# A change to a kernel

A Trainium2 kernel in raw Bass. Each change is traced through the code before it is run; then its result is given, and at the end why.

## The inputs

From the reference program:

~~~python
kernel_name = 'mk_gnn_preln_d4_gnn_r8_42e41d'
~~~

The reference program's inputs, by name, type and shape:

~~~text
x: float32 [6250, 128]
src: int32 [106250]
dst: int32 [106250]
edge_type_8: int32 [106250]
edge_weight: float32 [106250]
node_type_4: int32 [6250]
L0_gnn_W1: float32 [128, 128]
L0_gnn_b1: float32 [128]
L0_gnn_W2: float32 [128, 128]
L0_gnn_b2: float32 [128]
L1_gnn_W_Q: float32 [4, 128, 128]
L1_gnn_W_K: float32 [4, 128, 128]
L1_gnn_W_V: float32 [4, 128, 128]
L1_gnn_W_edge: float32 [8, 128, 128]
L1_gnn_mu: float32 [8]
L2_gnn_weight: float32 [128, 128]
L2_gnn_bias: float32 [128]
L3_gnn_Wh: float32 [128, 128]
L3_gnn_Wt: float32 [128, 128]
L3_gnn_We: float32 [128, 128]
L3_gnn_attn_p: float32 [8, 16]
L3_gnn_g_head: float32 [8, 16]
L3_gnn_g_tail: float32 [8, 16]
L3_gnn_ln1_g: float32 [128]
L3_gnn_ln1_b: float32 [128]
L3_gnn_ln2_g: float32 [128]
L3_gnn_ln2_b: float32 [128]
L3_gnn_W1: float32 [512, 128]
L3_gnn_b1: float32 [512]
L3_gnn_W2: float32 [128, 512]
L3_gnn_b2: float32 [128]
~~~

## The kernel

This version passes the check below. Parts that the changes do not touch are left out, as marked.

~~~python
from contextlib import ExitStack
import concourse.bass as bass
from concourse import mybir
from concourse.alu_op_type import AluOpType as ALU
F32, I32, BF16 = mybir.dt.float32, mybir.dt.int32, mybir.dt.bfloat16
ACT = mybir.ActivationFunctionType
AX = mybir.AxisListType
P = 128
N_NODES, N_EDGES = 6250, 106250
F = 128
HEADS, DH = 8, 16
NTYPES, ETYPES = 4, 8
FF = 4 * F
HOPS, ALPHA, EPS = 5, 0.15, 1e-5
NB = -(-N_NODES // P)
NPAD = NB * P
NWIN = NPAD + P
PAD_NODE = N_NODES
# ... lines 19 to 23 left out
TURNS = NT // TURN
# ... lines 25 to 30 left out
NTURNS = NB // BG
BW = BG * P
# ... lines 33 to 35 left out
LAPS = 3
# ... lines 37 to 52 left out
def hold(engine, env, semaphore, value):
    engine.wait_ge(semaphore, value)
    engine.sem_inc(env.held, 1)
def onehot_group(nc, env, out, first_tile, columns):
    return nc.vector.tensor_tensor(
        out, columns.unsqueeze(1).to_broadcast([P, GT, P]),
        env.dloc[:, bass.ds(first_tile, GT)].unsqueeze(2).to_broadcast([P, GT, P]), ALU.is_equal)
def window_starts(nc, engine, env, turn, count=1, before=0):
    _, starts = nc.values_load_multi_w_load_instructions(
        env.starts[0:1, bass.ds(turn * TURN + GT - before, count * TURN)], engines=(engine,), min_val=0, max_val=N_NODES,
        skip_runtime_bounds_check_because="a destination is a node's number, and PAD_NODE is N_NODES")
    return starts
def turns(engine, count, body):
    with engine.Fori(0, count - 1) as turn:
        body(turn, False)
    body(count - 1, True)
def load_phase(nc, env):
    with ExitStack() as ctx:
# ... lines 71 to 73 left out
        def sem(name):
            return env.semaphore(name + tag)
        dst_tiles = sb("dst_tiles", [P, NT], I32)
        starts_all = sb("starts_all", [P, NT], I32)
        iota_i = sb("iota_i", [P, P], I32)
        etype = sb("etype", [P, NT], I32)
        src_lin = sb("src_lin", [P, NT], I32)
        kidx = sb("kidx", [P, NT], I32)
        ntype = sb("ntype", [P, NB], I32)
        vecs = sb("vecs", [P, 3, F])
        rowdst = sb("rowdst", [P, RB, P], I32)
        loaded, cleared, ident0, made = sem("loaded"), sem("cleared"), sem("ident0"), sem("made")
        kidx_made, kidx_stored = sem("kidx_made"), sem("kidx_stored")
        vec_done = sem("vec_done")
        zero_stored = sem("zero_stored")
        block = ctx.enter_context(nc.Block())
        I = env.ins
        loads = [
            (dst_tiles[:, :], I["dst_tiles"]),
            (starts_all[:, :], I["starts"].to_broadcast([P, NT])),
            (env.starts[0:1, GT:GT + NT], I["starts"]),
            (src_lin[:, :], I["src_groups"].rearrange("g p u -> (g p u)").rearrange("(a b) -> a b", a=P)),
            (etype[:, :], I["etype_groups"].rearrange("g p u -> (g p u)").rearrange("(a b) -> a b", a=P)),
            (ntype[:, :], I["ntype"]),
            (env.eweight[:, 0:NT], I["eweight"]),
            (env.X[:, :, :], I["x"].rearrange("(b p) f -> p b f", p=P)),
            (rowdst[:, :, :], I["dst_rows"]),
            (env.L0W1[:, :], I["L0_gnn_W1"]), (env.L0W2[:, :], I["L0_gnn_W2"]), (env.L2W[:, :], I["L2_WT"]),
            (env.W3[:, 0:F], I["L3_WhT"]), (env.W3[:, FG:FG + F], I["L3_WtT"]),
            (env.W3[:, 2 * FG:2 * FG + F], I["L3_WeT"]),
        ]
        loads += [(env.rows[:, n, :], I[name].unsqueeze(0).to_broadcast([P, F])) for n, name in enumerate(env.row_names)]
        loads += [(vecs[:, n, :], I[name].unsqueeze(0).to_broadcast([P, F]))
                  for n, name in enumerate(("L3_attn", "L3_ghead", "L3_gtail"))]
        @block.sync
        def _(sp):
            for out, in_ in loads:
                sp.dma_start(out, in_).then_inc(loaded, 16)
            sp.wait_ge(kidx_made, 1)
            sp.dma_start(env.kidx_groups.rearrange("g p u -> (g p u)").rearrange("(a b) -> a b", a=P),
                         kidx[:, :]).then_inc(kidx_stored, 16)
            sp.wait_ge(cleared, 2)
            sp.dma_start(env.Qtab[NPAD:NWIN, :], env.acc[:, 0:F]).then_inc(zero_stored, 16)
            sp.dma_start(env.Dtab[NPAD:NWIN, :], env.acc[:, 0:FG]).then_inc(zero_stored, 16)
            sp.wait_ge(kidx_stored, 16)
            sp.wait_ge(zero_stored, 32)
        @block.gpsimd
        def _(pool):
            pool.memset(env.ident[:, :], 0.0).then_inc(ident0, 1)
            pool.iota(iota_i[:, :], pattern=[[1, P]], base=0, channel_multiplier=0).then_inc(made, 1)
            pool.wait_ge(ident0, 1)
            pool.affine_select(out=env.ident[:, :], in_=env.ident[:, :], compare_op=ALU.not_equal, fill=1.0,
                               base=0, pattern=[[-1, P]], channel_multiplier=1).then_inc(made, 1)
        @block.vector
        def _(dve):
            V = nc.vector
            done = [0]
            def link(ins):
                done[0] += 1
                ins.then_inc(vec_done, 1)
                dve.wait_ge(vec_done, done[0])
            V.memset(env.starts[:, 0:GT], 0)
            V.memset(env.starts[:, GT + NT:], 0)
            V.memset(env.dloc[:, :], 0.0).then_inc(cleared, 1)
            V.memset(env.acc[:, :], 0.0).then_inc(cleared, 1)
            link(V.memset(env.eweight[:, NT:NTX], 0.0))
            dve.wait_ge(loaded, 16 * len(loads))
            dve.wait_ge(made, 2)
            V.tensor_copy(env.iota[:, :], iota_i[:, :])
            V.tensor_tensor(env.dloc[:, 0:NT], dst_tiles[:, :], starts_all[:, :], ALU.subtract)
            V.tensor_copy(env.rowdstf[:, :, :], rowdst[:, :, :])
            V.scalar_tensor_tensor(out=kidx[:, :], in0=src_lin[:, :], scalar=float(ETYPES), in1=etype[:, :],
                                   op0=ALU.mult, op1=ALU.add).then_inc(kidx_made, 1)
            for t in range(NTYPES):
                V.tensor_scalar(env.nmask[:, :, t], ntype[:, :], float(t), None, ALU.is_equal)
            tmp = env.acc[:, NWIN - 3 * F:NWIN]
            link(V.tensor_tensor(tmp[:, F:2 * F], env.W3[:, 0:F], vecs[:, 1, :], ALU.mult))
            link(V.tensor_tensor(tmp[:, 2 * F:3 * F], env.W3[:, FG:FG + F], vecs[:, 2, :], ALU.mult))
            V.tensor_reduce(env.W3[:, F:FG], tmp[:, F:2 * F].rearrange("p (h d) -> p h d", h=HEADS), AX.X, ALU.add)
            V.tensor_reduce(env.W3[:, FG + F:2 * FG], tmp[:, 2 * F:3 * F].rearrange("p (h d) -> p h d", h=HEADS),
                            AX.X, ALU.add)
            link(V.tensor_scalar(vecs[:, 0, :], vecs[:, 0, :], 1.0 / DH, None, ALU.mult))
            link(V.tensor_tensor(env.W3[:, FG:FG + F], env.W3[:, FG:FG + F], vecs[:, 0, :], ALU.mult))
# ... lines 157 to 166 stand in the diff
    if behind is not None:
        behind(0)
    with engine.Fori(1, MEALS - 1) as lap:
        for n in range(LAP):
            body(lap, n, False)
        if behind is not None:
            behind(lap)
    for lap in range(MEALS - 1, MEALS + 1):
        for n in range(LAP if lap < MEALS else REST):
            body(lap, n, lap == MEALS)
        if behind is not None:
            behind(lap)
def lone_tile(lap, n):
    if isinstance(lap, int) and lap == 0:
        return None
    return LONE_TURN.index(n) if n in LONE_TURN else None
def aggregate_phase(nc, env, table, scale, clear, flags=None):
    with ExitStack() as ctx:
        tag = env.tag(ctx)
        def sb(name, shape, dt=F32):
            return ctx.enter_context(nc.sbuf_tensor(name + tag, shape, dt))
        def sem(name):
            return env.semaphore(name + tag)
# ... lines 190 to 195 stand in the diff
        sums = ctx.enter_context(nc.psum_tensor("sums" + tag, [P, BANKS, GT, P], F32))
        iota_near = ctx.enter_context(nc.psum_tensor("iota_near" + tag, [P, P], F32))
        iota_copied, lines_loaded = sem("iota_copied"), sem("lines_loaded")
        idx_loaded = [sem(f"idx_loaded{i}") for i in range(2)]
        fetched = [sem(f"fetched{k}") for k in range(RING)]
        lone_fetched = [sem(f"lone_fetched{x}") for x in range(LONE)]
        built = [sem(f"built{k}") for k in range(RING)]
        scaled, summed, added = (sem(n) for n in ("scaled", "summed", "added"))
        if flags == "make":
            n_flags = RB * FLAGW
            open_, kept = env.SC[:, 0:n_flags], env.den[:, 0:n_flags]
            ends = env.SC[0:1, n_flags:n_flags + 2 * NTR].bitcast(I32).rearrange("p (s t) -> p s t", s=2)
            endsf = env.SC[0:1, n_flags + 2 * NTR:n_flags + 4 * NTR].rearrange("p (s t) -> p s t", s=2)
            cont = env.W[0:1, 6 * NTR:7 * NTR + 1]
            tile_open, tile_kept = env.W[0:1, 0:3 * NTR], env.W[0:1, 3 * NTR:6 * NTR]
            sides, sidesf, met = sb("sides", [P, RB, 2], I32), sb("sidesf", [P, RB, 2]), sb("met", [P, RB, 2])
            sides_loaded, chain, open_made, kept_made, flags_stored = (sem(x) for x in (
                "sides_loaded", "chain", "open_made", "kept_made", "flags_stored"))
        full, whole = 16 * GT, 16 * P
        lap_full = LAP * full - 16 * LONE
        def fetched_by(lap, n, k):
            if k < RING - 1:
                return (lap * LAP + n) * full + full
            if isinstance(lap, int) and lap == 0:
                return n * full + full
            part = sum(full - 16 if m in LONE_TURN else full for m in range(n + 1))
            return lap * lap_full + (LAP * full - lap_full + part)
        def consumed(lap, x):
            return lap * LAP * RING + LONE_TURN[x] * RING + RING + RING
# ... lines 225 to 234 stand in the diff
        def _(sp):
            for turn in range(2):
                sp.dma_start(idx[:, turn, :, :].rearrange("p k u -> p (k u)"), env.ins["src_turns"][turn]
                             ).then_inc(idx_loaded[turn], 16)
            for x in range(LONE):
                t = LAP * TURN + LONE_TURN[x] * TURN + TURN - 1
                count = len(range(t, NT, LAP * TURN))
                sp.dma_start(lines[0:1, x, 0:count, :], env.ins["src_lines"][:, t:t + (count - 1) * LAP * TURN + 1:LAP * TURN, :]
                             ).then_inc(lines_loaded, 16)
# ... lines 244 to 250 stand in the diff
                if not (rest and n >= REST - 2):
                    sp.wait_ge(summed, turn * RING + RING + RING)
                    sp.dma_start(idx[:, n % 2, :, :].rearrange("p k u -> p (k u)"),
                                 env.ins["src_turns"][bass.ds(turn + 2, 1), :, :].rearrange("a p u -> (a p) u")
                                 ).then_inc(idx_loaded[n % 2], 16)
                if rest:
                    return
                first_lap, last_lap = isinstance(lap, int) and lap == 0, isinstance(lap, int) and lap == MEALS - 1
                a, b = n * pace, (n + 1) * pace
                for i, (x, size) in enumerate(((2, P), (3, P), (4, SP_SHARE))):
                    first, end = max(a - i * P, 0), min(b - i * P, size)
                    if first < end and not (last_lap and LONE_TURN[x] >= REST):
                        if first == 0 and not first_lap:
                            sp.wait_ge(summed, consumed(lap, x))
                        for part in range(first, end, ROWS_AT_ONCE):
                            pick(sp, mybir.EngineType.SP, x, lap, part, min(end, part + ROWS_AT_ONCE))
            lap_turns(sp, body)
            if flags == "make":
                for kind, made, rows_, tiles in ((1, kept_made, kept, tile_kept), (0, open_made, open_, tile_open)):
                    sp.wait_ge(made, 1)
                    sp.dma_start(env.rowflags[kind].rearrange("(b p) w -> p b w", p=P),
                                 rows_.rearrange("p (b w) -> p b w", b=RB)).then_inc(flags_stored, 16)
                    sp.dma_start(env.tileflags[kind:kind + 1, :, :],
                                 tiles.rearrange("p (j t) -> p j t", j=3)).then_inc(flags_stored, 16)
# ... lines 275 to 286 stand in the diff
                        act.wait_ge(summed, consumed(lap, x))
                    for first in range(begin, P, ROWS_AT_ONCE):
                        pick(act, mybir.EngineType.Activation, x, lap, first, min(P, first + ROWS_AT_ONCE))
            lap_turns(act, lambda lap, n, rest: None, fetch)
        @block.gpsimd
        def _(pool):
            def body(lap, n, rest):
                turn = lap * LAP + n
                for k in range(RING):
                    hold(pool, env, summed, turn * RING + k + 1)
                    if k == 0:
                        hold(pool, env, idx_loaded[n % 2], lap * (LAP // 2 * 16) + (n // 2 * 16 + 16))
                    for u in range(GT):
                        if (k, u) == (RING - 1, GT - 1) and lone_tile(lap, n) is not None:
                            continue
                        nc.gpsimd.indirect_dma_start(
                            rows[:, k, u, :], None, table,
                            bass.IndirectOffsetOnAxis(ap=idx[:, n % 2, k, u:u + 1], axis=0)).then_inc(fetched[k], 16)
            lap_turns(pool, body)
        @block.tensor
        def _(pe):
            pe.sem_inc(summed, RING)
            def body(lap, n, rest):
                turn = lap * LAP + n
                for k in range(RING):
                    g = turn * RING + k
                    x = lone_tile(lap, n) if k == RING - 1 else None
                    pe.wait_ge(built[k], turn + 1)
                    pe.wait_ge(added, g * GT + GT)
                    if scale is not None:
                        pe.wait_ge(scaled, g + 1)
                    else:
                        pe.wait_ge(fetched[k], fetched_by(lap, n, k))
                        if x is not None:
                            pe.wait_ge(lone_fetched[x], lap * whole)
                    for u in range(GT):
                        lhsT = lone[:, x, :] if x is not None and u == GT - 1 else rows[:, k, u, :]
                        ins = nc.tensor.matmul(sums[:, k % BANKS, u, :], lhsT=lhsT, rhs=onehot[:, k, u, :],
                                               start=True, stop=True)
                    ins.then_inc(summed, 1)
            lap_turns(pe, body)
        @block.vector
        def _(dve):
            def build(g, k):
                onehot_group(nc, env, onehot[:, k, :, :], g * GT, iota_near[:, :]).then_inc(built[k], 1)
            def weighed(v, first_tile, count):
                if scale == "heads":
                    v = v.rearrange("p u (h d) -> p (u h) d", d=DH)
                    w = env.W[:, bass.ds(first_tile * HEADS, count * HEADS)]
                else:
                    w = env.eweight[:, bass.ds(first_tile, count)]
                return nc.vector.tensor_tensor(v, v, w.unsqueeze(2).to_broadcast([P, v.shape[1], v.shape[2]]), ALU.mult)
            def scale_rows(lap, n, k):
                if scale is None:
                    return
                t = ((lap * LAP + n) * RING + k) * GT
                x = lone_tile(lap, n) if k == RING - 1 else None
                count = GT if x is None else GT - 1
                dve.wait_ge(fetched[k], fetched_by(lap, n, k))
                ins = weighed(rows[:, k, 0:count, :], t, count)
                if x is not None:
                    dve.wait_ge(lone_fetched[x], lap * whole)
                    ins = weighed(lone[:, x:x + 1, :], t + count, 1)
                ins.then_inc(scaled, 1)
            def make_flags():
                V = nc.vector
                done = [0]
                def link(ins):
                    done[0] += 1
                    ins.then_inc(chain, 1)
                    dve.wait_ge(chain, done[0])
                kept_rows = kept.rearrange("p (b w) -> p b w", b=RB)
                d = env.rowdstf
                first, last = kept_rows[:, :, P + 1:2 * P + 1], kept_rows[:, :, 2 * P + 1:3 * P + 1]
                single = tile_kept[:, 2 * NTR:3 * NTR]
                V.memset(kept_rows[:, :, 0:1], 0.0)
                V.memset(kept_rows[:, :, P:P + 1], 0.0)
                V.memset(cont, 0.0)
                V.tensor_tensor(kept_rows[:, :, 1:P], d[:, :, 1:P], d[:, :, 0:P - 1], ALU.is_equal)
                V.tensor_tensor(first, d[:, :, :], d[:, :, 0:1].to_broadcast([P, RB, P]), ALU.is_equal)
                V.tensor_tensor(last, d[:, :, :], d[:, :, P - 1:P].to_broadcast([P, RB, P]), ALU.is_equal)
                dve.wait_ge(sides_loaded, 32)
                V.tensor_copy(endsf, ends)
                link(V.tensor_copy(sidesf[:, :, :], sides[:, :, :]))
                V.tensor_tensor(met[:, :, 0:1], sidesf[:, :, 0:1], d[:, :, 0:1], ALU.is_equal)
                V.tensor_tensor(cont[:, 1:NTR], endsf[:, 0, 1:NTR], endsf[:, 1, 0:NTR - 1], ALU.is_equal)
                V.tensor_tensor(single, endsf[:, 0, :], endsf[:, 1, :], ALU.is_equal)
                link(V.tensor_tensor(met[:, :, 1:2], sidesf[:, :, 1:2], d[:, :, P - 1:P], ALU.is_equal))
                V.tensor_tensor(first, first, met[:, :, 0:1].to_broadcast([P, RB, P]), ALU.mult)
                V.tensor_tensor(last, last, met[:, :, 1:2].to_broadcast([P, RB, P]), ALU.mult)
                V.tensor_tensor(tile_kept[:, 0:NTR], single, cont[:, 0:NTR], ALU.mult)
                link(V.tensor_tensor(tile_kept[:, NTR:2 * NTR], single, cont[:, 1:NTR + 1], ALU.mult))
                link(V.tensor_copy(single, cont[:, 0:NTR]))
                dve.sem_inc(kept_made, 1)
# ... lines 381 to 386 stand in the diff
            if clear:
                nc.vector.memset(env.acc[:, 0:NWIN], 0.0)
            nc.vector.memset(ready_mark[:, :], 0.0).then_inc(added, BANKS * GT)
            if flags == "make":
                make_flags()
            scale_rows(0, 0, 0)
            def body(lap, n, rest):
                turn = lap * LAP + n
                starts = window_starts(nc, mybir.EngineType.DVE, env, turn)
                last_turn = rest and n == REST - 1
                for k in range(RING):
                    g = turn * RING + k
                    if k < RING - 1:
                        scale_rows(lap, n, k + 1)
                    elif n < LAP - 1 and not last_turn:
                        scale_rows(lap, n + 1, 0)
                    elif not last_turn:
                        scale_rows(lap + 1, 0, 0)
                    dve.wait_ge(summed, g + RING + 1)
                    for u in range(GT):
                        dve.wait_ge(added, g * GT + u + BANKS * GT)
                        a = env.acc[:, bass.ds(starts[k * GT + u], P)]
                        nc.vector.tensor_tensor(a, a, sums[:, k % BANKS, u, :], ALU.add).then_inc(added, 1)
                    if not (last_turn and k >= RING - AHEAD):
                        build(g + AHEAD, (k + AHEAD) % RING)
            lap_turns(dve, body)
def attend_phase(nc, env, table, index_groups, windows, heads, width, floor, tiny, factor):
    with ExitStack() as ctx:
        tag = env.tag(ctx)
        def sb(name, shape, dt=F32):
            return ctx.enter_context(nc.sbuf_tensor(name + tag, shape, dt))
        def sem(name):
            return env.semaphore(name + tag)
        gated = width > F
        H, R = heads, TURN * heads
        SLOTS = LAPS * RING
        full = width + F
        rows = env.big[:, 0:SLOTS * GT * full].rearrange("p (k u f) -> p k u f", k=SLOTS, u=GT)
        onehot = sb("onehot", [P, SLOTS, GT, P])
        idx = sb("idx", [P, RING, GT], I32)
        win = sb("win", [P, RING, GT, width])
        spread = sb("spread", [P, 2, GT, P])
        score = sb("score", [P, TURN, H])
        gate = sb("gate", [P, TURN, H]) if gated else None
        max_flags, sum_flags = sb("max_flags", [R, FLAGW]), sb("sum_flags", [R, FLAGW])
        max_tiles, sum_tiles = sb("max_tiles", [H, 3, TURN]), sb("sum_tiles", [H, 3, TURN])
        floored = sb("floored", [R, P]) if floor is not None else None
        top, drop, ex = sb("top", [R, P]), sb("drop", [R, P]), sb("ex", [R, P])
        opened = sb("opened", [R, P]) if gated else None
        total, share = sb("total", [R, P]), sb("share", [R, P])
        at_ends, back_mine, carried = sb("at_ends", [R, 2, TURN]), sb("back_mine", [R, 2, TURN]), sb("carried", [R, 2])
        runs_max, runs_sum = sb("runs_max", [H, 2 * RUN]), sb("runs_sum", [H, 2 * RUN])
        new_top, fall, decay = sb("new_top", [H, 1]), sb("fall", [H, 1]), sb("decay", [H, 1])
        old_sum, new_sum, ratio = sb("old_sum", [H, 1]), sb("new_sum", [H, 1]), sb("ratio", [H, 1])
        score_row, fading = sb("score_row", [R, P]), sb("fading", [P, 1])
        of_tile, of_head = sb("of_tile", [R, TURN]), sb("of_head", [R, H])
        to_rows, to_features = sb("to_rows", [H, TURN, H]), sb("to_features", [H, H, F // H])
        ident_b = sb("ident_b", [P, P], BF16)
        wcol = sb("wcol", [P, TURN]) if not gated else None
        warmed = sb("warmed", [1, 2]) if gated else None
        flip = ctx.enter_context(nc.psum_tensor("flip" + tag, [P, GT, P], F32))
        stride = 2 * P if gated else P
        want = ctx.enter_context(nc.psum_tensor("want" + tag, [P, 2, GT, stride], F32))
        sums = ctx.enter_context(nc.psum_tensor("sums" + tag, [P, 2, GT, P], F32))
        small = ctx.enter_context(nc.psum_tensor("small" + tag, [P, 4 * P], F32))
        row_flags = env.headflags if gated else env.rowflags
        repeated = None if gated else sem("repeated")
        score_rows, gate_rows = small[0:R, 0:P], small[0:R, P:2 * P]
        weights = small[:, 2 * P:2 * P + R]
        ends = small[0:H, 3 * P:3 * P + 2 * TURN].rearrange("p (s t) -> p s t", s=2)
        back = small[0:R, 3 * P + 2 * TURN:3 * P + 4 * TURN].rearrange("p (s t) -> p s t", s=2)
        rescale = small[:, 3 * P + 4 * TURN:3 * P + 4 * TURN + 1]
        def view(runs):
            return runs[:, :].rearrange("p (s w) -> p s w", s=2)[:, :, 0:TURN]
        idx_loaded = [sem(f"idx_loaded{k}") for k in range(RING)]
        win_loaded = [sem(f"win_loaded{k}") for k in range(RING)]
        gathered = [sem(f"gathered{k}") for k in range(SLOTS)]
        max_loaded, sum_loaded = sem("max_loaded"), sem("sum_loaded")
        constants, built, flipped, spread_ready, wanted, multiplied, scored, scaled, summed, added, rescaled = (
            sem(n) for n in ("constants", "built", "flipped", "spread_ready", "wanted", "multiplied", "scored",
# ... lines 467 to 474 left out
        def every_turn(engine, body):
            step = 2 * LAPS
            first, last = LAPS, LAPS + (TURNS - LAPS) // step * step
            for T in range(-1, first):
                body(T, T % LAPS, T // LAPS)
            with engine.Fori(0, (last - first) // step) as it:
                for j in range(step):
                    body(it * step + first + j, j % LAPS, it * 2 + 1 + j // LAPS)
# ... lines 483 to 491 left out
        def _(sp):
            def load_flags(kind, c, flags, tiles, loaded):
                sp.dma_start(flags[:, :], row_flags[kind, bass.ds(c * R, R), :]).then_inc(loaded, 16)
                sp.dma_start(tiles[:, :, :],
                             env.tileflags[kind:kind + 1, :, bass.ds(c * TURN, TURN)].to_broadcast([H, 3, TURN])
                             ).then_inc(loaded, 16)
            def body(T, third, lap):
                if is_group(T * RING):
                    starts = window_starts(nc, mybir.EngineType.SP, env, T)
                for k in range(RING):
# ... lines 502 to 508 left out
                    if is_group(g):
                        sp.wait_ge(scored, g + 1)
                        sp.dma_start(idx[:, k, :], index_groups[bass.ds(g, 1), :, :].rearrange("a p u -> (a p) u")
                                     ).then_inc(idx_loaded[k], 16)
                        for u in range(GT):
                            sp.dma_start(win[:, k, u, :], windows[bass.ds(starts[k * GT + u], P), :]
                                         ).then_inc(win_loaded[k], 16)
                    if not gated and k == 1 and is_group(g):
                        for kind in range(2):
                            sp.dma_start(
                                env.headflags[kind, bass.ds(T * TURN * HEADS, TURN * HEADS), :].rearrange(
                                    "(t h) w -> t h w", h=HEADS),
                                env.rowflags[kind, bass.ds(T * TURN, TURN), :].unsqueeze(1).to_broadcast(
# ... lines 522 to 526 left out
        def _(pool):
            pool.wait_ge(summed, SLOTS)
            def body(T, third, lap):
                for k in range(RING):
                    g = T * RING + k
                    if is_group(g):
                        pool.wait_ge(summed, g + 1)
                        hold(pool, env, idx_loaded[k], T * 16 + 16)
                        for u in range(GT):
                            nc.gpsimd.indirect_dma_start(
                                rows[:, slot(third, k), u, :], None, table,
# ... lines 538 to 609 left out
        def _(act):
            def copy_weights(c):
                hold(act, env, weights_turned, c + 1)
                nc.scalar.copy(fading[:, :], rescale)
                if gated:
                    nc.scalar.copy(env.W[:, bass.ds(c * R, R)], weights).then_inc(weights_copied, 1)
                else:
                    nc.scalar.copy(wcol[:, :], weights).then_inc(weights_copied, 1)
            def body(T, third, lap):
                c = T - 1
                for k in range(RING):
# ... lines 621 to 639 left out
                    if is_group(g + 3):
# ... lines 641 to 643 left out
                        for u in range(GT):
                            ins = nc.scalar.activation(onehot[:, at, u, :], env.iota[:, :], ACT.Abs,
                                                       bias=env.dloc[:, bass.ds(n * GT + u, 1)], scale=-1.0)
# ... lines 647 to 663 left out
        def _(dve):
# ... lines 665 to 668 left out
            V.tensor_copy(to_rows[:, :, :], env.ident[0:H, 0:H].unsqueeze(1).to_broadcast([H, TURN, H]))
            V.tensor_copy(to_features[:, :, :], env.ident[0:H, 0:H].unsqueeze(2).to_broadcast([H, H, F // H]))
# ... lines 671 to 678 left out
            own = of_tile[:, :].unsqueeze(1).to_broadcast([R, 2, TURN])
            def scale_rows(a, third, k):
                v = rows[:, slot(third + 1, k), :, width:full].rearrange("p u (h d) -> p u h d", h=H)
                w = env.W[:, bass.ds(a * GT * H, GT * H)].rearrange("p (u h) -> p u h", h=H)
                V.tensor_tensor(v, v, w.unsqueeze(3).to_broadcast([P, GT, H, F // H]), ALU.mult).then_inc(scaled, 1)
            def body(T, third, lap):
# ... lines 685 to 692 left out
                def add(b, k, u):
# ... lines 694 to 696 left out
                    col = bass.ds(starts[k * GT + u], P)
                    V.tensor_tensor(env.acc[:, col], env.acc[:, col], sums[:, (k + 1) % 2, u, :], ALU.add
                                    ).then_inc(added, 1)
                for k in range(RING):
# ... lines 701 to 765 left out
                    if k == 1 and is_chunk(T - 2):
                        dve.wait_ge(weights_copied, T - 1)
                        dve.wait_ge(added, b * GT + 2 * GT)
                        col = env.acc[:, bass.ds(starts[GT], 1)]
# ... lines 770 to 794 left out
                    if here and k == 0:
                        after_link()
                        V.tensor_tensor(at_ends[:, :, :], top[:, ::P - 1].unsqueeze(2).to_broadcast([R, 2, TURN]), own,
# ... lines 798 to 801 left out
                    if here and k == 2:
                        after_link()
                        V.tensor_tensor(at_ends[:, :, :], total[:, ::P - 1].unsqueeze(2).to_broadcast([R, 2, TURN]), own,
# ... lines 805 to 836 left out
                    if here and k == 2:
                        after_link()
                        for part in (runs_sum[:, 0:1], old_sum[:, :]):
                            linked(V.tensor_tensor(part, part, sum_tiles[:, 2, 0:1], ALU.mult))
# ... lines 841 to 846 left out
                    if here and k == 3:
# ... lines 848 to 852 left out
                        if gated:
                            V.tensor_tensor(env.ratios[:, bass.ds(c, 1)], old_sum[:, :], new_sum[:, :], ALU.mult)
# ... lines 855 to 860 left out
def settle_phase(nc, env):
    with ExitStack() as ctx:
# ... lines 863 to 865 left out
        def sem(name):
            return env.semaphore(name + tag)
# ... lines 868 to 880 left out
        def _(sp):
            sp.dma_start(sides[:, :, :], env.ins["chunk_ends"].unsqueeze(0).to_broadcast([H, 2, TURNS])
# ... lines 883 to 894 left out
        def _(dve):
# ... lines 896 to 916 left out
            V.tensor_tensor(fix_heads[:, :, :], fix[:, :].unsqueeze(2).to_broadcast([H, TURNS, H]),
                            env.ident[0:H, 0:H].unsqueeze(1).to_broadcast([H, TURNS, H]), ALU.mult
                            ).then_inc(fix_made, 1)
            link(V.tensor_tensor(mask[:, :, :], dst_tiles[:, :].rearrange("p (c t) -> p c t", t=TURN),
                                 last_dst[:, :].unsqueeze(2).to_broadcast([P, TURNS, TURN]), ALU.is_equal))
            dve.wait_ge(fix_spread, 1)
            link(V.tensor_tensor(change[:, :, :, :], mask[:, :, :].unsqueeze(3).to_broadcast([P, TURNS, TURN, H]),
                                 wide[:, :].rearrange("p (c h) -> p c h", h=H).unsqueeze(2).to_broadcast(
# ... lines 925 to 928 left out
NCOLS = PARTS + 1
# ... lines 930 to 933 left out
def degrees_phase(nc, env):
    with ExitStack() as ctx:
# ... lines 936 to 938 left out
        def sem(name):
            return env.semaphore(name + tag)
# ... lines 941 to 1015 left out
        def _(dve):
# ... lines 1017 to 1032 left out
            V.tensor_scalar(first_col[:, :], base_i[0:1, :], 2, None, ALU.logical_shift_left)
            link(V.tensor_copy(base[:, :], base_i[:, :]))
            V.tensor_tensor(high_b[:, :].rearrange("p (j t) -> p j t", t=PAIR),
                            high[:, :].rearrange("p (j t) -> p j t", t=PAIR),
                            base[:, :].unsqueeze(2).to_broadcast([P, NPAIRS, PAIR]), ALU.subtract)
            left = env.eweight[:, 0:NT]
            for part in range(PARTS):
                link(V.tensor_copy(columns[:, :, part], left))
                if part < PARTS - 1:
                    link(V.tensor_tensor(rest[:, :], left, columns[:, :, part], ALU.subtract))
                left = rest[:, :]
            dve.wait_ge(cleared, 1)
            def build(turn, k, built):
                t = turn * TURN + k * GT
                V.tensor_tensor(onehot[:, turn % 2, k, :, :], iota_b[:, :].unsqueeze(1).to_broadcast([P, GT, P]),
                                low_b[:, t:t + GT].unsqueeze(2).to_broadcast([P, GT, P]), ALU.is_equal
                                ).then_inc(built, 1)
            def add(j, col):
# ... lines 1051 to 1053 left out
                a = nodes[:, j % 2, :, :].rearrange("p b c -> p (b c)")[:, bass.ds(col, BLOCKS * NCOLS)]
# ... lines 1055 to 1057 left out
            for turn in range(TURNS):
# ... lines 1059 to 1061 left out
                V.tensor_tensor(mask[:, turn % 2, :, :],
                                high_b[:, t:t + TURN].unsqueeze(2).to_broadcast([P, TURN, BLOCKS]),
                                iota_b[:, 0:BLOCKS].unsqueeze(1).to_broadcast([P, TURN, BLOCKS]), ALU.is_equal
# ... lines 1065 to 1068 left out
                V.tensor_tensor(parts[:, turn % 2, :, :, :],
                                mask[:, turn % 2, :, :].unsqueeze(3).to_broadcast([P, TURN, BLOCKS, NCOLS]),
                                columns[:, t:t + TURN, :].unsqueeze(2).to_broadcast([P, TURN, BLOCKS, NCOLS]), ALU.mult
                                ).then_inc(parts_ready, 1)
                build(turn, 2, built2)
                if turn * 2 % batch == 0:
                    count = min(batch, NPAIRS - turn * 2)
                    _, more = nc.values_load_multi_w_load_instructions(
                        first_col[0:1, turn * 2:turn * 2 + count], engines=(mybir.EngineType.DVE,), min_val=0,
                        max_val=N_NODES // P * NCOLS,
                        skip_runtime_bounds_check_because="a destination is a node's number, and PAD_NODE is N_NODES")
# ... lines 1080 to 1136 left out
    def __init__(self, dve, env, sem, it, steps, before=0):
        self.env = env
        self.dve, self.sem, self.steps, self.it, self.n = dve, sem, steps, it, before
        self.before = before
# ... lines 1141 to 1146 left out
def node_phase(nc, env, kind):
    with ExitStack() as ctx:
# ... lines 1149 to 1151 left out
        def sem(name):
            return env.semaphore(name + tag)
# ... lines 1154 to 1178 left out
        table = {"start": env.Htab, "conv1": env.Htab, "attend": env.Htab, "hop": env.Ftab, "conv3": env.Feat}.get(kind)
# ... lines 1180 to 1183 left out
        def table_rows(tab, it, half):
            a, z = HALVES[half]
            return tab[bass.ds(it * BW + a * P, (z - a) * P), :].rearrange("(b p) f -> p b f", p=P)
        def x_block(it, b):
            return env.X[:, bass.ds(it * BG + b, 1), :].rearrange("p a f -> p (a f)")
        def den_block(it, b):
            return env.den[:, bass.ds(it * BW + b * P, P)]
# ... lines 1191 to 1195 left out
        def _(sp):
            for half in both:
                sp.sem_inc(stored[half], 16)
            with sp.Fori(0, NTURNS) as it:
# ... lines 1200 to 1204 left out
                if table is not None:
                    for half in both:
                        a, z = HALVES[half]
                        sp.wait_ge(rows_ready[half], now(it))
                        sp.dma_start(table_rows(table, it, half), stored_rows[:, a:z, :]).then_inc(stored[half], 16)
            if table is not None:
                for half in both:
                    sp.wait_ge(stored[half], 16 * NTURNS + 16)
        def stage(engine, copy, it, half):
            a, z = cols(half)
            hold(engine, env, product_ready[half], before(it))
            copy(staged[:, a:z], env.acc[:, bass.ds(it * BW + a, z - a)]).then_inc(acc_staged[half], 1)
# ... lines 1217 to 1224 left out
        if take or refill:
            @block.tensor
            def _(pe):
                def multiply(it):
                    for half in both:
                        pe.wait_ge(acc_staged[half], it + 1)
                        pe.wait_ge(product_free[half], before(it))
                        for b in range(*HALVES[half]):
                            part = staged[:, b * P:(b + 1) * P]
                            if weight is not None:
                                ins = nc.tensor.matmul(prod[:, b * P:(b + 1) * P], lhsT=part, rhs=weight[:, :],
                                                       start=True, stop=True)
                            else:
                                ins = nc.tensor.transpose(prod[:, b * P:(b + 1) * P], part, env.ident[:, :])
# ... lines 1239 to 1260 left out
        def _(act):
# ... lines 1262 to 1266 left out
            def body(it, last):
# ... lines 1268 to 1298 left out
                if refill:
                    for half in both:
                        a, z = cols(half)
                        hold(act, env, flipped[half], now(it))
                        nc.scalar.copy(env.acc[:, bass.ds(it * BW + a, z - a)], flip[:, a:z]).then_inc(refilled[half], 1)
# ... lines 1304 to 1306 left out
        def _(dve):
# ... lines 1308 to 1311 left out
            def program_of(it, link):
                def views(half):
                    a, z = HALVES[half]
                    n = z - a
                    x_half = env.X[:, bass.ds(it * BG + a, n), :]
                    h_half = env.den[:, bass.ds(it * BW + a * P, n * P)].rearrange("p (b f) -> p b f", b=n)
# ... lines 1318 to 1320 left out
                def dis(a, n):
                    return per_node(env.dis[:, bass.ds(it * BG + a, n), factor:factor + 1], n)
                def row(name, n):
                    return env.rows[:, env.row_names.index(name), :].unsqueeze(1).to_broadcast([P, n, F])
                def take_in(half):
# ... lines 1326 to 1331 left out
                    if take:
# ... lines 1333 to 1338 left out
                        if kind in ("hop", "last"):
                            to = outrow[:, a:z, :] if kind == "hop" else h_half
                            ins = V.scalar_tensor_tensor(
                                out=to.rearrange("p b f -> p (b f)"),
                                in0=env.SC[:, bass.ds(it * BW + lo, hi - lo)], scalar=ALPHA, in1=products,
# ... lines 1344 to 1418 left out
def project_phase(nc, env, kind):
    with ExitStack() as ctx:
# ... lines 1421 to 1423 left out
        def sem(name):
            return env.semaphore(name + tag)
# ... lines 1426 to 1449 left out
        def steps(engine, step):
# ... lines 1451 to 1458 left out
            first, last = 2, (NB - 1) // 2
            for n in range(-1, 2 * first):
                step(at(n // 2, n % 2, n))
            with engine.Fori(first, last) as pair:
# ... lines 1463 to 1466 left out
        def after(engine, semaphore, count):
            if not (isinstance(count, int) and count <= 0):
                engine.wait_ge(semaphore, count)
        @block.sync
        def _(sp):
            if att:
# ... lines 1473 to 1477 left out
                sp.dma_start(mu[:, :], env.ins["L1_gnn_mu"].unsqueeze(0).to_broadcast([P, ETYPES])
                             ).then_inc(weights_loaded, 16)
            def step(stage_of):
                if att and (b := stage_of(1)):
                    n, half, s = b
                    sp.wait_ge(copied, n + 1)
                    sp.dma_start(env.Qtab[bass.ds(n * P, P), :], outc[:, s, 0:F]).then_inc(q_stored[s], 16)
                if b := stage_of(LAG):
                    n, half, s = b
                    rows = bass.ds(n * P, P)
# ... lines 1488 to 1540 left out
        def _(dve):
            if att:
# ... lines 1543 to 1546 left out
                nc.vector.tensor_tensor(WE[:, :, :], WE[:, :, :], mu[:, :].unsqueeze(2).to_broadcast([P, ETYPES, F]),
                                        ALU.mult).then_inc(weights_ready, 1)
            def step(stage_of):
                if b := stage_of(-1):
                    n, half, s = b
                    after(dve, flipped, n - 1)
                    h_block = env.den[:, bass.ds(n * P, P)]
                    if att:
                        kinds = env.nmask[:, bass.ds(n, 1), :].rearrange("p a t -> p (a t)")
                        nc.vector.tensor_tensor(masked[:, s, :, :], h_block.unsqueeze(1).to_broadcast([P, NTYPES, F]),
                                                kinds.unsqueeze(2).to_broadcast([P, NTYPES, F]), ALU.mult
# ... lines 1558 to 1560 left out
                if not att and (b := stage_of(1)):
# ... lines 1562 to 1564 left out
                    nc.vector.tensor_scalar(tail, tail, env.logdeg[:, bass.ds(n, 1)], None, ALU.mult
# ... lines 1566 to 1576 left out
        def _(act):
            def step(stage_of):
# ... lines 1579 to 1594 left out
                if att and (b := stage_of(2)):
# ... lines 1596 to 1598 left out
                    v_row = outc[:, s, 2 * F:3 * F].unsqueeze(1).to_broadcast([P, ETYPES, F])
                    nc.scalar.copy(kv[:, s, :, F:2 * F], v_row).then_inc(v_ready, 1)
            steps(act, step)
def feed_forward_phase(nc, env, out):
    with ExitStack() as ctx:
# ... lines 1604 to 1606 left out
        def sem(name):
            return env.semaphore(name + tag)
# ... lines 1609 to 1623 left out
        def _(sp):
# ... lines 1625 to 1628 left out
            with sp.Fori(0, NTURNS - 1) as it:
                sp.wait_ge(y_ready, it + 1)
                sp.dma_start(out[bass.ds(it * BW, BW), :].rearrange("(b p) f -> p b f", p=P), y[:, :, :]
                             ).then_inc(stored, 16)
            sp.wait_ge(y_ready, NTURNS)
            first = (NTURNS - 1) * BW
            full = (N_NODES - first) // P
            rest = N_NODES - first - full * P
            sp.dma_start(out[first:first + full * P, :].rearrange("(b p) f -> p b f", p=P), y[:, 0:full, :]
                         ).then_inc(stored, 16)
            sp.dma_start(out[first + full * P:N_NODES, :], y[0:rest, full, :]).then_inc(stored, 16)
# ... lines 1640 to 1681 left out
        def _(dve):
            dve.sem_inc(biased, 1)
            def take_rows(it):
                nc.vector.tensor_copy(h[:, :, :], env.den[:, bass.ds(it * BW, BW)].rearrange(
                    "p (b f) -> p b f", b=BG)).then_inc(taken, 1)
            def finish(it, last):
# ... lines 1688 to 1692 left out
                b2 = env.rows[:, env.row_names.index("L3_gnn_b2"), :].unsqueeze(1).to_broadcast([P, BG, F])
# ... lines 1694 to 1696 left out
                nc.vector.tensor_tensor(y[:, :, :], y[:, :, :], env.X[:, bass.ds(it * BG, BG), :], ALU.add
# ... lines 1698 to 1703 left out
    env.ins = ins
# ... lines 1705 to 1763 left out
def kernel(**inputs):
# ... lines 1765 to 1807 left out
    ins = {k: nc.dram_tensor(f"in_{k}", v.shape, mybir.dt.from_np(v.dtype), kind="ExternalInput").ap()
           for k, v in arrays.items()}
    out = nc.dram_tensor("out", (N_NODES, F), F32, kind="ExternalOutput").ap()
# ... lines 1811 to 1813 left out
~~~

## The check

Each version is built for the chip and then run in the instruction-level simulator with its race detector on. The run must end, and the outputs must be finite and agree with the reference within bounds. A version can fail by a data race, a semaphore race, a deadlock, NaN or inf, wrong values, a read of memory that it has not written, or a refusal by the build. The simulator fills memory that was never written with NaN and refuses most reads of bytes that still belong to an earlier tile.

## Change 1, to the kernel above

~~~diff
--- before.py
+++ after.py
@@ -157,10 +157,11 @@
 LAP = 8
 MEALS = TURNS // LAP
 REST = TURNS - MEALS * LAP
-LONE_TURN = (1, 4, 0, 3, 7)
+LONE_TURN = (1, 3, 0, 2, 5, 6)
 LONE = len(LONE_TURN)
 ROWS_AT_ONCE = 24
-SP_SHARE = 32
+SP_SHARE = 96
+ROW_BYTES = 4 * F
 def lap_turns(engine, body, behind=None):
     for n in range(LAP):
         body(0, n, False)
@@ -190,6 +191,9 @@
         rows = sb("rows", [P, RING, GT, F])
         lone = sb("lone", [P, LONE, F])
         lines = sb("lines", [1, LONE, MEALS, P], I32)
+        lines_scaled = sem("lines_scaled")
+        bytes_of_table = table.bitcast(mybir.dt.uint8).rearrange("n b -> (n b)").unsqueeze(0)
+        lone_bytes = lone[:, :, :].bitcast(mybir.dt.uint8)
         idx = sb("idx", [P, 2, RING, GT], I32)
         onehot = sb("onehot", [P, RING, GT, P])
         ready_mark = sb("ready_mark", [P, 1])
@@ -225,10 +229,10 @@
         def pick(engine, kind, x, lap, first, end):
             _, nodes = nc.values_load_multi_w_load_instructions(
                 lines[0:1, x, bass.ds(lap, 1), first:end].rearrange("o l p -> o (l p)"), engines=(kind,),
-                min_val=0, max_val=N_NODES - 1,
+                min_val=0, max_val=(N_NODES - 1) * ROW_BYTES,
                 skip_runtime_bounds_check_because="a source is a node's number, and the padding is 0")
             for i, node in enumerate(nodes):
-                engine.dma_start(lone[first + i:first + i + 1, x, :], table[bass.ds(node, 1), :]
+                engine.dma_start(lone_bytes[first + i:first + i + 1, x, :], bytes_of_table[:, bass.ds(node, ROW_BYTES)]
                                  ).then_inc(lone_fetched[x], 16)
         block = ctx.enter_context(nc.Block())
         @block.sync
@@ -244,7 +248,7 @@
             if flags == "make":
                 sp.dma_start(sides[:, :, :], env.ins["dst_sides"]).then_inc(sides_loaded, 16)
                 sp.dma_start(ends, env.ins["dst_ends"].unsqueeze(0)).then_inc(sides_loaded, 16)
-            sp.wait_ge(lines_loaded, 16 * LONE)
+            sp.wait_ge(lines_scaled, 1)
             pace = (2 * P + SP_SHARE) // LAP
             def body(lap, n, rest):
                 turn = lap * LAP + n
@@ -275,12 +279,12 @@
                 sp.wait_ge(flags_stored, 64)
         @block.scalar
         def _(act):
-            act.wait_ge(lines_loaded, 16 * LONE)
+            act.wait_ge(lines_scaled, 1)
             def fetch(lap):
                 if isinstance(lap, int) and lap == MEALS:
                     return
                 first_lap, last_lap = isinstance(lap, int) and lap == 0, isinstance(lap, int) and lap == MEALS - 1
-                for x, begin in ((0, 0), (1, 0), (4, SP_SHARE)):
+                for x, begin in ((0, 0), (1, 0), (4, SP_SHARE), (5, 0)):
                     if last_lap and LONE_TURN[x] >= REST:
                         continue
                     if not first_lap:
@@ -381,6 +385,11 @@
                 V.tensor_scalar(open_, kept, -1.0, BIG, ALU.add, ALU.mult)
                 V.tensor_scalar(tile_open, tile_kept, -1.0, BIG, ALU.add, ALU.mult).then_inc(open_made, 1)
             nc.vector.tensor_copy(iota_near[:, :], env.iota[:, :]).then_inc(iota_copied, 1)
+            dve.wait_ge(lines_loaded, 16 * LONE)
+            short = min(x for x in range(LONE) if LONE_TURN[x] >= REST)
+            for part in (lines[:, 0:short, :, :], lines[:, short:LONE, 0:MEALS - 1, :]):
+                ins = nc.vector.tensor_scalar(part, part, ROW_BYTES.bit_length() - 1, None, ALU.logical_shift_left)
+            ins.then_inc(lines_scaled, 1)
             dve.wait_ge(iota_copied, 1)
             for g in range(AHEAD):
                 build(g, g)
~~~

### Trace

1. The hunks in order.
- Constants: `LONE_TURN` becomes (1, 3, 0, 2, 5, 6), so `LONE` goes from 5 to 6. `SP_SHARE` goes from 32 to 96. `ROW_BYTES` = 4 * 128 = 512.
- Aggregate setup: new semaphore `lines_scaled` and byte views of `table` and `lone`. `lone`, `lines` and `lone_fetched` each grow by one entry.
- `pick`: `max_val` becomes 6249 * 512, and both sides of the row DMA become uint8 views.
- SP: its `lines_loaded` wait becomes a `lines_scaled` wait.
- ACT: the same wait changes, and x = 5 joins the fetch list.
- DVE: a wait for `lines_loaded`, two in-place shifts of `lines`, and one increment of `lines_scaled`.

2. Sizes. The lines defining `NT`, `RING` and `GT` are left out. `R = TURN * heads` partitions with 8 heads, and `k == 3` as the last branch, fit RING = 4, GT = 4, TURN = 16. Then 106250 / 128 rounds up to 831 tiles, padded to NT = 832, TURNS = 52, MEALS = 6, REST = 4. The rest of the trace uses these.

3. Line loads. For turn L, `t = 128 + 16L + 15` and `count = len(range(t, 832, 128))`.
- L = 0 gives t = 143, count 6.
- L = 3 gives t = 191, with last index 191 + 640 = 831, so count 6 and slice end 832, within NT.
- L = 5 gives t = 223, last 735, count 5. L = 6 gives t = 239, last 751, count 5.

Thus x = 0..3 have six written laps and x = 4, 5 have five.

4. Does the shift read unwritten words? `short = min(x ... if LONE_TURN[x] >= REST)` picks x = 4. The parts are `lines[:, 0:4, :, :]`, fully written, and `lines[:, 4:6, 0:5, :]`, exactly the five written laps. They are disjoint and together cover each loaded word once. The reordered tuple, with all values below 4 first, makes the cut valid. Closed.

5. Is the shift legal and exact? `512.bit_length() - 1` is 9. Input and output are int32 in SBUF on one partition, with three free dimensions and the same pattern. The Trainium skill's page on DVE scalar operands and raw-bit mode says logical shifts are exact on the 32-bit lane and that immediates go in as raw bits. The largest result is 6249 * 512 = 3199488. The fp32 limit of 2^24 is not involved. The form `V.tensor_scalar(first_col..., 2, None, ALU.logical_shift_left)` is already used with an integer immediate. The in-place operands coincide exactly, so this is not the shifted partial overlap of the two-port mode.

6. Ordering around `lines`. SP issues six DMAs, each `.then_inc(lines_loaded, 16)`, and DVE waits for 16 * 6 = 96, the full sum, so no partial completion can satisfy it. The second shift carries `ins.then_inc(lines_scaled, 1)`; does it cover the first? The Trainium skill calls the VectorE queue strict FIFO and says that a held-back pipeline flush is not a visibility fence for a following read on DVE. Here the reader is SP or ACT, after the semaphore of the later instruction. The first shift has 4 * 6 * 128 = 3072 elements and the second 2 * 5 * 128 = 1280 behind it, while the fence exception concerns the tail of the preceding instruction as read by the very next one. `open_` is likewise published by the increment on `tile_open`, so this detector accepts the later in-order instruction as covering the earlier. Both consumers wait for `lines_scaled` >= 1, and nothing writes `lines` later.

7. Can the new wait close a cycle? SP sends idx, lines, and with flags also `sides` and `ends`, before `sp.wait_ge(lines_scaled, 1)`. DVE's `lines_loaded` wait needs only DMAs already issued. The `sides_loaded` wait in `make_flags` comes later and is also fed before SP's wait. In lap 0 ACT waits for DVE only. PE and Pool need no ACT row in lap 0. No cycle.

8. SP row shares. `pace = (256 + 96) // 8 = 44`, and 8 * 44 = 352 exactly.
- n = 0: x = 2 rows 0..44. n = 1: 44..88.
- n = 2: x = 2 rows 88..128, x = 3 rows 0..4. The wait `consumed(lap, 3)` = 32 lap + 8 + 8, equal to the wait at the top of that body.
- n = 3, 4: x = 3 rows 4..92.
- n = 5: x = 3 rows 92..128, x = 4 rows 0..8. `consumed(lap, 4)` = 32 lap + 28, again the top wait.
- n = 6, 7: x = 4 rows 8..96.

All 352 rows are issued and no wait asks for a later turn. ACT takes x = 4 rows 96..128, so the split has neither gap nor overlap.

9. ACT shares. x = 0, 1, 4, 5 have turns 1, 3, 5, 6, so the waits are 12, 20, 28, 32 above 32 lap, in rising order. Rows for lap + 1 are fetched only after lap's use of that slot. Each of the six `lone_fetched` semaphores gets 128 * 16 = 2048 per lap. The consumer waits `lap * whole`, for example 2048 at lap 1. An increment for the next lap cannot come early, since it follows `summed` of the previous use. In lap 0 the slots are empty, and skipping the wait is sound.

10. Rest lap. Lap 6 runs n = 0..3, giving x = 2, 0, 3, 1, all in `LONE_TURN`. In lap 5 the test `LONE_TURN[x] >= REST` skips only x = 4, 5, and the other four are fetched from line lap 5, which exists. Nothing reads slots 4 and 5 in lap 6.

11. Pool counts. `full` = 64 and `lap_full` = 512 - 96 = 416. At lap 1, n = 0, k = 3: 416 + 96 + 48 = 560. Actual: 8 * 64 in lap 0 plus 48 is 560. At lap 1, n = 7, part = 6 * 48 + 2 * 64 = 416, giving 928 = 512 + 416. At lap 6, n = 3: 2496 + 96 + 192 = 2784, and actual is 512 + 5 * 416 + 192 = 2784. Correct.

12. Byte addressing. `table.bitcast(uint8)` gives rows of 512 bytes; flattened and unsqueezed it is [1, N * 512]. `bass.ds(node, 512)` with node already times 512 names the old row. The last end is 3199488 + 512 = 6250 * 512, inside any table the old bound allowed. The destination is `lone_bytes[row, x, :]`, [1, 512] uint8, so there is no cast and HWDGE remains allowed. Any byte start is aligned for a 1-byte dtype. Is the table contiguous? Its whole row was copied into an F-wide slot, and `Qtab` takes F columns with `:`; the declarations are left out. A column view would break the flattening, but no printed line makes one. The semaphore still rises by 16.

13. Space and registers. `lone` grows 512 B and `lines` 6 * 128 * 4 = 3072 B per partition. The total cannot be formed because the environment's allocations are left out. In `attend_phase`, `onehot` is 24576 B, and with `win`, `spread`, `max_flags` and `sum_flags` added that phase is larger than this one in printed tensors. `pick` still loads at most 24 values. No PSUM tensor changes.

14. Weighing. Coverage of rows, pool counts, lap cuts and semaphore sums all agree. The riskiest new access is the shift of partly loaded `lines`, closed by `lines[:, short:LONE, 0:MEALS - 1, :]` behind the wait for 96. What remains is the builder's handling of the byte view of the table and the unseen space total. The forecast is a pass.

Verdict before the run: it passes the check (chance of passing: 84 in 100).

### Result

The version passed the check. It also gave the right result on a Trainium2 chip.

## Why change 1 passed

A near version read memory that it had not written, or went out of bounds:

~~~text
RuntimeError: Attempt to read data for sbuf tensor lines_4 (id: 69) accessed memory that's potentially conflicting with
  - rest_2 (line 945, 
~~~

From that version to this one:

~~~diff
--- before.py
+++ after.py
@@ -387,6 +387,8 @@
             nc.vector.tensor_copy(iota_near[:, :], env.iota[:, :]).then_inc(iota_copied, 1)
             dve.wait_ge(lines_loaded, 16 * LONE)
-            nc.vector.tensor_scalar(lines[:, :, :, :], lines[:, :, :, :], ROW_BYTES.bit_length() - 1, None,
-                                    ALU.logical_shift_left).then_inc(lines_scaled, 1)
+            short = min(x for x in range(LONE) if LONE_TURN[x] >= REST)
+            for part in (lines[:, 0:short, :, :], lines[:, short:LONE, 0:MEALS - 1, :]):
+                ins = nc.vector.tensor_scalar(part, part, ROW_BYTES.bit_length() - 1, None, ALU.logical_shift_left)
+            ins.then_inc(lines_scaled, 1)
             dve.wait_ge(iota_copied, 1)
             for g in range(AHEAD):
~~~

The easiest place to break is the new in-place shift of `lines`. The SP loads write only `0:count` laps per slot. With NT = 832, TURN = 16 and MEALS = 6 (inferred; the lines of NT and TURN are left out), slots 0 to 3 (turns 1, 3, 0, 2) get six laps. Slots 4 and 5 (turns 5, 6) start at tiles 223 and 239 and get five. Their lap 5, 2 * 128 = 256 words, is never written.

The near version shifted `lines[:, :, :, :]`, so it read those words too. Its message says the read of `lines_4` met memory potentially conflicting with `rest_2`, likely the `rest` tensor of an earlier phase whose bytes `lines` reuses. It does not name the element.

Here `short` is 4, and the parts `lines[:, 0:short, :, :]` and `lines[:, short:LONE, 0:MEALS - 1, :]` cover exactly the loaded words, once each. `dve.wait_ge(lines_loaded, 16 * LONE)` waits for all six DMAs, 96. Later, the test `last_lap and LONE_TURN[x] >= REST` keeps SP and ACT off the unwritten lap.

The rule, that bytes of an earlier tile may not be read, comes from the checker and the message. The shift by 9 is exact by the skill page on raw-bit mode.

The trace in hindsight. The forecast was right. Steps 3 and 4 decided it: they counted six and five written laps and matched them to the two parts, which is what the near version's failure shows. Step 2 rested on inferred values for left-out constants. Step 6 inferred from `open_` and `tile_open` that one increment on the later shift is accepted as covering the earlier; the pass settles this for the checker, and the chip run gave right results without proving the ordering in general. Step 12 left open whether the table can be flattened to bytes, and step 13 left the space total open; build, simulator pass and chip run settle both for this version.

To carry over. When a compute instruction is added over a whole buffer that DMAs fill to different lengths per slot, count the written extent of each slot and check that the operand stops there, even if later readers skip the rest.
